# A change to a kernel

A Trainium2 kernel in raw Bass. Each change is traced through the code before it is run; then its result is given, and at the end why.

## The inputs

From the reference program:

~~~python
kernel_name = 'mk_gnn_resnorm_d2_gnn_r32_baa2d3'
~~~

The reference program's inputs, by name, type and shape:

~~~text
x: float32 [3125, 128]
src: int32 [100000]
dst: int32 [100000]
edge_attr_16: float32 [100000, 16]
edge_attr_16_n2: float32 [100000, 16]
L0_gnn_Wq: float32 [128, 64]
L0_gnn_Wang_k: float32 [128, 16]
L0_gnn_Wlin_k: float32 [128, 64]
L0_gnn_W1k: float32 [16, 64]
L0_gnn_b1k: float32 [64]
L0_gnn_W2k: float32 [64, 64]
L0_gnn_Wang_v: float32 [128, 16]
L0_gnn_Wlin_v: float32 [128, 128]
L0_gnn_W1v: float32 [16, 64]
L0_gnn_b1v: float32 [64]
L0_gnn_W2v: float32 [64, 128]
L0_gnn_Wdot: float32 [8, 8]
L0_gnn_Wout: float32 [128, 128]
L1_gnn_W1: float32 [3, 128, 128]
L1_gnn_b1: float32 [3, 128]
L1_gnn_W2: float32 [3, 128, 128]
L1_gnn_b2: float32 [3, 128]
L1_gnn_gamma: float32 [3, 128]
L1_gnn_beta: float32 [3, 128]
~~~

## The kernel

This version passes the check below. Parts that the changes do not touch are left out, as marked.

~~~python
from contextlib import ExitStack
import concourse.bass as bass
from concourse import mybir
F32 = mybir.dt.float32
F16 = mybir.dt.float16
I32 = mybir.dt.int32
BF16 = mybir.dt.bfloat16
ALU = mybir.AluOpType
ACT = mybir.ActivationFunctionType
AX_X = mybir.AxisListType.X
def gnn(nc, x, src, dst, edge_attr, edge_sh, Wq, Wang_k, Wlin_k, W1k, b1k, W2k, Wang_v, Wlin_v, W1v, b1v, W2v,
        Wdot, Wout, L_W1, L_b1, L_W2, L_b2, L_gamma, L_beta, out):
    N, D = x.shape
    E = src.shape[0]
    A = edge_attr.shape[1]
    HID = W1k.shape[1]
    DK = W2k.shape[1]
    HD = Wdot.shape[0]
    H = DK // HD
    DVH = D // H
    L = L_W1.shape[0]
    P = 125
    NB = N // P
    T = E // P
    G = 4
    GE = G * P
    IT = E // (2 * GE)
    CH = 10
    CE = E // CH
    CT = T // CH
    CG = (E // GE) // CH
    CHH = CH * H
    NC = E // GE
    SK = 4
    WA = 20
    NWA = -(-N // WA)
    RA = NC + NWA - 1
    SA = 2 * NC
    QA = SA // SK
    RB = NC + NB - 1
    SB = -(-RB // 16) * 16
    QB = SB // SK
    PW = NB * WA
    GW = 500 // WA
    BIG = -1.0e30
    W = D + H
    NG = [(g, min(4, NB - g)) for g in range(0, NB, 4)]
    assert N == NB * P and E == IT * 2 * GE and RA <= SA and QA <= 128 and E == CH * CE and GW * WA == 4 * P
    ctx = ExitStack()
    with ctx:
        def sb(name, shape, dt=F32):
            return ctx.enter_context(nc.sbuf_tensor(name, shape, dt))
        def sem(name):
            return ctx.enter_context(nc.semaphore(name))
        def dram(name, shape, dt=F32):
            return nc.dram_tensor(name, shape, dt, kind="Internal").ap()
# ... lines 57 to 59 left out
        DUMMY = 4
        adj = dram("adj", (NWA + DUMMY, P, PW), BF16)
        adj_res = dram("adj_res", (NWA + DUMMY, P, PW), BF16)
# ... lines 63 to 74 left out
        Wlk = sb("Wlk", [D, DK])
        Wlv = sb("Wlv", [D, D])
        W1c = sb("W1c", [2 * A, 2 * HID])
        W2kb = sb("W2kb", [2 * HID, DK])
        W2vb = sb("W2vb", [2 * HID, D])
        b1c = sb("b1c", [2 * HID, 1])
        Wang_pad = sb("Wang_pad", [D, 2, 2 * A])
        WangT = sb("WangT", [2 * A, 2, D])
# ... lines 83 to 96 left out
        goal = sb("goal", [1, SA], I32)
# ... lines 98 to 103 left out
        flag_i = sb("flag_i", [1, 2], I32)
        flag_col = sb("flag_col", [100, 1])
        x_nm = sb("x_nm", [P, NB, D])
        idx_src = sb("idx_src", [P, 2, G], I32)
        idx_dst = sb("idx_dst", [P, 2, G], I32)
        es = sb("es", [P, 2, G, 2, A])
        ring = sb("ring", [P, 16, D])
        xg = ring[:, 0:2 * G, :]
        qg = ring[:, 2 * G:3 * G, :].rearrange("p a (b d) -> p (a b) d", b=2)
        radk = sb("radk", [P, 2, G, DK])
        radv = sb("radv", [P, 2, G, D])
        kt = sb("kt", [P, 2, G, DK])
        vo = sb("vo", [P, 2, G, D])
        alpha_em = sb("alpha_em", [P, T * H])
        bufA = sb("bufA", [128, CE])
        bufR = sb("bufR", [128, CE])
# ... lines 120 to 122 left out
        rest = bufA[0:P, GW * PW // 2:GW * PW // 2 + 8 * D].rearrange("p (s e) -> p s e", s=2)
        parts = bufP[0:P, 0:NB * 3 * D].rearrange("p (b w f) -> p b w f", b=NB, w=3)
        yk, yv, hidT = (bufA[:, k * 2 * GE:(k + 1) * 2 * GE].rearrange("p (q e) -> p q e", q=2) for k in range(3))
        al = bufA[0:CHH, :]
        run = bufR[0:CHH, :]
        pen = bufP[0:CHH, 0:CE + 1]
        dst_s = sb("dst_s", [CHH, 1], I32)
# ... lines 130 to 137 left out
        cnt_bf = bufR[0:P, 3500:4000].bitcast(BF16).rearrange("p (s c) -> p s c", s=2)
        cnt_res = bufR[0:P, 4000:4500].bitcast(BF16).rearrange("p (s c) -> p s c", s=2)
# ... lines 140 to 146 left out
        ends = sb("ends", [CHH, 4])
# ... lines 148 to 156 left out
        bank = [ctx.enter_context(nc.psum_tensor(f"bank{i}", [128, 512], F32)) for i in range(8)]
        def rows(buf, n, k):
            return buf[0:n, k * SK * GE:(k + 1) * SK * GE].rearrange("s (k e) -> s k e", k=SK)
# ... lines 160 to 175 left out
        s_idx = [sem(f"s_idx{q}") for q in range(2)]
        s_es = [sem(f"s_es{q}") for q in range(2)]
        s_gx = [sem(f"s_gx{q}") for q in range(2)]
        s_gq = [sem(f"s_gq{q}") for q in range(2)]
        s_vst = [sem(f"s_vst{q}") for q in range(2)]
        s_T, s_gk, s_gv, s_hid, s_E = sem("s_T"), sem("s_gk"), sem("s_gv"), sem("s_hid"), sem("s_E")
        s_sTc, s_xTc, s_hidc, s_radc = sem("s_sTc"), sem("s_xTc"), sem("s_hidc"), sem("s_radc")
        s_y, s_v, s_t1, s_t2, s_al, s_vfree = (sem("s_y"), sem("s_v"), sem("s_t1"), sem("s_t2"), sem("s_al"),
                                               sem("s_vfree"))
        s_afree, s_st = sem("s_afree"), sem("s_st")
        s_pad, s_relaid = sem("s_pad"), sem("s_relaid")
        s_halo, s_dsts, s_alT, s_alc = sem("s_halo"), sem("s_dsts"), sem("s_alT"), sem("s_alc")
        s_endsd, s_endT, s_carT, s_rowE = sem("s_endsd"), sem("s_endT"), sem("s_carT"), sem("s_rowE")
        s_sub, s_exp, s_eT, s_eTc = sem("s_sub"), sem("s_exp"), sem("s_eT"), sem("s_eTc")
        s_vld = [sem(f"s_vld{u}") for u in range(4)]
        s_oh, s_sc, s_mm, s_acc, s_ready = sem("s_oh"), sem("s_sc"), sem("s_mm"), sem("s_acc"), sem("s_ready")
        s_deg0, s_deg, s_degT, s_flag, s_flagT = sem("s_deg0"), sem("s_deg"), sem("s_degT"), sem("s_flag"), sem("s_flagT")
        s_keepr, s_keepT, s_goal = sem("s_keepr"), sem("s_keepT"), sem("s_goal")
        s_ohA, s_bm, s_cnt, s_cbf, s_cres = sem("s_ohA"), sem("s_bm"), sem("s_cnt"), sem("s_cbf"), sem("s_cres")
        s_adst = [sem(f"s_adst{k}") for k in range(2)]
        s_arst = [sem(f"s_arst{k}") for k in range(2)]
# ... lines 197 to 203 left out
        s_out = sem("s_out")
        def done(g):
            return g + 3
        def one_ago(g):
            return g + 2
        def two_ago(g):
            return g + 1
        PASS_A = [s_T, s_hid, s_E, s_sTc, s_xTc, s_hidc, s_radc, s_y, s_al]
        NA = [(d * GW, min(GW, NWA - d * GW)) for d in range(-(-NWA // GW))]
        NGRP = len(NG)
        assert len(NA) == NGRP
        LG = [(l, d) for l in range(L) for d in range(NGRP)]
        block = ctx.enter_context(nc.Block())
        @block.sync
        def _(sp):
            with nc.allow_non_contiguous_dma(reason="one value for each chunk"):
                sp.dma_start(first_dst[:, :], dst.rearrange("(o c e) -> o c e", o=1, e=GE)[:, :, 0]).then_inc(s_fd, 16)
            sp.wait_ge(s_deg0, 1)
            sp.dma_start(deg0.bitcast(I32), dst.rearrange("(p e) -> p e", p=100)).then_inc(s_deg, 16)
            sp.dma_start(deg1.bitcast(I32)[0:99, :], dst[256:256 + 99000].rearrange("(p e) -> p e", p=99)).then_inc(s_deg, 16)
            sp.dma_start(deg1.bitcast(I32)[99:100, 0:E - 99256], dst[99256:E].rearrange("(p e) -> p e", p=1)).then_inc(s_deg, 16)
            sp.dma_start(x_nm[:, :, :], x.rearrange("(b p) f -> p b f", p=P)).then_inc(s_x, 16)
            sp.wait_ge(s_zero, 1)
            loads = [(Wq_sb[:, :], Wq), (Wlk[:, :], Wlin_k), (Wlv[:, :], Wlin_v),
                     (W1c[0:A, 0:HID], W1k), (W1c[0:A, HID:], W1v), (W2kb[0:HID, :], W2k), (W2vb[HID:, :], W2v),
                     (b1c[0:HID, :], b1k.rearrange("(a b) -> a b", b=1)),
                     (b1c[HID:, :], b1v.rearrange("(a b) -> a b", b=1)),
                     (Wang_pad[:, 0, A:], Wang_k), (Wang_pad[:, 1, A:], Wang_v)]
# ... lines 232 to 255 left out
            v_v = v_table.rearrange("(i q p j) f -> i q p (j f)", p=P, q=2, j=G)
            def one(view, i):
                return view[bass.ds(i, 1)] if not isinstance(i, int) else view[i:i + 1]
            def load(i, q):
                sp.dma_start(idx_src[:, q, :], one(src_v, i)[0, q]).then_inc(s_idx[q], 16)
                sp.dma_start(idx_dst[:, q, :], one(dst_v, i)[0, q]).then_inc(s_idx[q], 16)
                sp.dma_start(es[:, q, :, 0, :], one(ea_v, i)[0, q]).then_inc(s_es[q], 16)
                sp.dma_start(es[:, q, :, 1, :], one(sh_v, i)[0, q]).then_inc(s_es[q], 16)
            def store(i, q):
                sp.wait_ge(s_v, 2 * i + q + 1)
                sp.sem_inc(s_pad, 1)
                sp.dma_start(one(v_v, i)[0, q], vo[:, q, :, :].rearrange("p j f -> p (j f)")).then_inc(s_vst[q], 16)
            def stored(i):
                for q in range(2):
                    sp.wait_ge(s_vst[q], 16 * i + 16)
                    sp.sem_inc(s_vfree, 1)
            def put(n, k):
                w = sp.value_load(goal[0:1, bass.ds(n, 1)], min_val=0, max_val=NWA + DUMMY - 1)
                sp.wait_ge(s_cbf, n + 2)
                sp.sem_inc(s_pad, 1)
                sp.dma_start(adj[bass.ds(w, 1)][0], cnt_bf[:, k, :]).then_inc(s_adst[k], 16)
                with sp.If(over):
                    sp.wait_ge(s_cres, n + 1)
                    sp.sem_inc(s_pad, 1)
                    sp.dma_start(adj_res[bass.ds(w, 1)][0], cnt_res[:, k, :]).then_inc(s_arst[k], 16)
                sp.sem_inc(s_pad, 1)
            def put_done(i, k, m):
                sp.wait_ge(s_adst[k], 32 * i + 16 * m + 16)
                sp.sem_inc(s_pad, 1)
                with sp.If(over):
                    sp.wait_ge(s_arst[k], 32 * i + 16 * m + 16)
                    sp.sem_inc(s_pad, 1)
                sp.sem_inc(s_afree, 1)
            sp.wait_ge(s_goal, 1)
            sp.wait_ge(s_flag, 1)
            over = sp.value_load(flag_i[0:1, 0:1], min_val=0, max_val=1)
            sp.sem_inc(s_vfree, 2)
            sp.sem_inc(s_afree, 2)
            for q in range(2):
                load(0, q)
            with sp.Fori(0, IT - 1) as i:
                for q in range(2):
                    g = 2 * i + q
                    sp.wait_ge(s_gx[q], 16 * G * (i + 1))
                    sp.wait_ge(s_gq[q], 16 * G * (i + 1))
                    sp.sem_inc(s_pad, 1)
                    sp.wait_ge(s_T, done(g))
                    sp.sem_inc(s_pad, 1)
                    load(i + 1, q)
                    put(4 * i + 2 * q, 0)
                    put(4 * i + 2 * q + 1, 1)
                    store(i, q)
                    put_done(i, 0, q)
                    put_done(i, 1, q)
                stored(i)
            for q in range(2):
                put(4 * (IT - 1) + 2 * q, 0)
                put(4 * (IT - 1) + 2 * q + 1, 1)
                store(IT - 1, q)
                put_done(IT - 1, 0, q)
                put_done(IT - 1, 1, q)
            stored(IT - 1)
            sp.wait_ge(s_halo, 1)
            sp.wait_ge(s_al, 2 * IT + 2)
            dview = bufR[0:CHH, :].bitcast(I32)
            for c in range(CH):
                sp.dma_start(dview[c * H:(c + 1) * H, :], dst[c * CE:(c + 1) * CE].partition_broadcast(H)).then_inc(s_dsts, 16)
                if c < CH - 1:
                    sp.dma_start(dst_s[c * H:(c + 1) * H, :], dst[(c + 1) * CE:(c + 1) * CE + 1].partition_broadcast(H)).then_inc(s_dsts, 16)
            v_c = v_table.rearrange("(c p j) f -> c p (j f)", p=P, j=G)
            with sp.Fori(0, SB // 4) as i:
                for u in range(4):
                    c = sp.value_load(walkB[0:1, 0, bass.ds(4 * i + u, 1)], min_val=0, max_val=NC - 1)
                    sp.wait_ge(s_sc, 4 * i + u + 1)
                    sp.sem_inc(s_pad, 1)
                    sp.dma_start(ring[:, 4 * u:4 * u + 4, :].rearrange("p j f -> p (j f)"), v_c[bass.ds(c, 1)][0]).then_inc(s_vld[u], 16)
            def residue(n):
                w0, nw = NA[n % NGRP]
                with sp.If(over):
                    sp.wait_ge(s_main, n + 1)
                    sp.dma_start(adj_sb[n % 2][:, 0:nw, :], adj_res[w0:w0 + nw].rearrange("w p c -> p w c")).then_inc(s_ares, 16)
                sp.sem_inc(s_pad, 1)
            for n, (l, d) in enumerate(LG):
# ... lines 339 to 343 left out
                else:
                    sp.wait_ge(s_ready, 1)
                sp.dma_start(adj_sb[n % 2][:, 0:nw, :], adj[w0:w0 + nw].rearrange("w p c -> p w c")).then_inc(s_ald[n % 2], 16)
                if n >= 1:
                    residue(n - 1)
# ... lines 349 to 354 left out
        def _(pool):
            pool.memset(ident[:, :], 0.0).then_inc(s_ident0, 1)
            pool.wait_ge(s_ident0, 1)
            pool.affine_select(out=ident[:, :], in_=ident[:, :], compare_op=ALU.not_equal, fill=1.0, base=0,
                               pattern=[[-1, 128]], channel_multiplier=1).then_inc(s_ident, 1)
            pool.iota(iota_i[:, :], pattern=[[1, P]], base=0, channel_multiplier=0).then_inc(s_iota, 1)
            pool.iota(iota_pair_i[:, :], pattern=[[1, PW]], base=0, channel_multiplier=0).then_inc(s_iota, 1)
            for k, q in enumerate((QA, QB)):
                pool.iota(step_i[k][:, :], pattern=[[q, SK]], base=0, channel_multiplier=1).then_inc(s_iota, 1)
            pool.iota(chunk_i[:, :], pattern=[[1, NC]], base=0, channel_multiplier=0).then_inc(s_iota, 1)
            pool.iota(dummy_i[:, :], pattern=[[0, SA // DUMMY], [1, DUMMY]], base=NWA, channel_multiplier=0).then_inc(s_iota, 1)
            pool.wait_ge(s_steps, 1)
            for rws, table, ci in ((srcR, src, c_i[0]), (dstR, dst, c_i[0]), (dstRB, dst, c_i[1])):
                for k in range(SK):
                    pool.indirect_dma_start(rws[:, k, :].bitcast(I32), None, table.rearrange("(c e) -> c e", e=GE),
                                            bass.IndirectOffsetOnAxis(ap=ci[:, k:k + 1], axis=0)).then_inc(s_rows, 16)
            pool.wait_ge(s_qst, 16)
            with pool.Fori(0, IT) as i:
                for q in range(2):
                    g = 2 * i + q
                    pool.wait_ge(s_idx[q], 32 * i + 32)
                    pool.wait_ge(s_T, two_ago(g))
                    pool.wait_ge(s_al, two_ago(g))
                    pool.sem_inc(s_pad, 1)
                    for j in range(G):
                        pool.indirect_dma_start(xg[:, q * G + j, :], None, x,
                                                bass.IndirectOffsetOnAxis(ap=idx_src[:, q, j:j + 1], axis=0)).then_inc(s_gx[q], 16)
                    for j in range(G):
                        pool.indirect_dma_start(qg[:, q * G + j, :], None, q_table,
                                                bass.IndirectOffsetOnAxis(ap=idx_dst[:, q, j:j + 1], axis=0)).then_inc(s_gq[q], 16)
        @block.scalar
        def _(act):
            for s in (s_sTc, s_xTc, s_hidc, s_radc):
                act.sem_inc(s, 2)
            act.wait_ge(s_wangT, 1)
            act.copy(WangT[:, :, :], bank[7][0:2 * A, 0:2 * D].rearrange("p (w f) -> p w f", w=2)).then_inc(s_wang, 1)
            for k, (g, m) in enumerate(NG):
                act.wait_ge(s_xnT, k + 1)
                act.copy(fT[:, g * P:(g + m) * P], bank[k % 2][:, 0:m * P]).then_inc(s_xn, 1)
            for k, (g, m) in enumerate(NG):
                act.wait_ge(s_qT, k + 1)
                act.copy(h1T[0:DK, g * P:(g + m) * P], bank[2 + k % 2][0:DK, 0:m * P]).then_inc(s_qTc, 1)
            def copies(g, q):
                act.wait_ge(s_T, done(g))
                act.wait_ge(s_hid, two_ago(g))
                act.copy(sT[:, q, :], bank[1][0:2 * A, 0:GE]).then_inc(s_sTc, 1)
                act.wait_ge(s_y, two_ago(g))
                act.copy(xT[:, q, :], bank[0][:, 0:GE]).then_inc(s_xTc, 1)
            def relu(g, q):
                act.wait_ge(s_hid, done(g))
                act.wait_ge(s_E, two_ago(g))
                act.activation(hidT[:, q, :], bank[1][:, 0:GE], ACT.Relu, bias=b1c[:, 0:1]).then_inc(s_hidc, 1)
            def rads(g, q):
                act.wait_ge(s_E, done(g))
                act.wait_ge(s_al, two_ago(g))
                act.copy(radk[:, q, :, :], bank[5][0:P, 256:512].rearrange("p (j k) -> p j k", j=G))
                act.copy(radv[:, q, :, :], bank[7][0:P, :].rearrange("p (j k) -> p j k", j=G)).then_inc(s_radc, 1)
            def narrow(n, k):
                act.wait_ge(s_cnt, n + 2)
                act.wait_ge(s_afree, n + 1)
                act.copy(cnt_bf[:, k, :], cnt[:, k, :]).then_inc(s_cbf, 1)
            act.sem_inc(s_cbf, 1)
            with act.Fori(0, IT) as i:
                for q in range(2):
                    g = 2 * i + q
                    copies(g, q)
                    relu(g, q)
                    narrow(2 * g, 0)
                    rads(g, q)
                    narrow(2 * g + 1, 1)
            for k in range(0, CG):
                if k % 2 == 1:
                    act.wait_ge(s_alT, k + 1)
# ... lines 428 to 431 left out
            base = {"nf": 0}
            def features():
                for k, (g, m) in enumerate(NG):
                    act.wait_ge(s_nfT, base["nf"] + k + 1)
                    act.copy(fT[:, g * P:(g + m) * P], bank[k % 2][:, 0:m * P]).then_inc(s_nfc, 1)
                base["nf"] += len(NG)
            def root(n, sd, var, scale):
                act.wait_ge(s_var, n)
                act.activation(sd, var, ACT.Sqrt, bias=eps[0:sd.shape[0], 0:1], scale=scale).then_inc(s_sd, 1)
            features()
            root(1, st25[:, 2, :], st25[:, 1, :], 1.0 / D)
            for k, (g, m) in enumerate(NG):
                act.wait_ge(s_nfT, NGRP + k + 1)
                act.copy(fT[:, g * P:(g + m) * P], bank[k % 2][:, 0:m * P]).then_inc(s_nfc, 1)
            def split(n, g, m, of):
                act.copy(parts[:, g:g + m, 0, :], of).then_inc(s_hi, 1)
                act.wait_ge(s_r1, n + 1)
                act.copy(parts[:, g:g + m, 1, :], rest[:, n % 2, 0:m * D].rearrange("p (b f) -> p b f", b=m)).then_inc(s_mid, 1)
            for k, (g, m) in enumerate(NG):
                act.wait_ge(s_ready, 1)
# ... lines 452 to 467 left out
        def _(pe):
# ... lines 469 to 474 left out
            pe.matmul(bank[5][0:QA, 0:2 * NC], lhsT=ones[:, 0:QA], rhs=start_row[:, :, :].rearrange("o w c -> o (w c)"),
                      start=True, stop=True).then_inc(s_startB, 1)
            pe.wait_ge(s_degT, 1)
            pe.transpose(bank[6][0:1, 0:100], flag_col[:, :], ident[0:100, 0:100]).then_inc(s_flagT, 1)
# ... lines 479 to 489 left out
            for k, (g, m) in enumerate(NG):
# ... lines 491 to 493 left out
                pe.matmul(bank[2 + k % 2][0:DK, 0:m * P], lhsT=Wq_sb[:, :], rhs=fT[:, g * P:(g + m) * P],
                          start=True, stop=True).then_inc(s_qT, 1)
            pe.wait_ge(s_qTc, len(NG))
            for k, g in enumerate(range(0, NB, 8)):
# ... lines 498 to 515 left out
            pe.wait_ge(s_keepr, 1)
            pe.matmul(bank[6][0:P, 0:SA], lhsT=ones[:, 0:P], rhs=keep_row[:, :], start=True, stop=True).then_inc(s_keepT, 1)
            pe.wait_ge(s_goal, 1)
            def turn(i, q, g):
                pe.wait_ge(s_gx[q], 16 * G * i + 16 * G)
                pe.wait_ge(s_es[q], 32 * i + 32)
                pe.wait_ge(s_xTc, one_ago(g))
                pe.wait_ge(s_hidc, one_ago(g))
                for j in range(G):
                    pe.transpose(bank[1][0:2 * A, j * P:(j + 1) * P], es[:, q, j, :, :].rearrange("p w a -> p (w a)"),
                                 ident[0:P, 0:P])
                for j in range(G):
                    mm = pe.transpose(bank[0][:, j * P:(j + 1) * P], xg[:, q * G + j, :], ident[0:P, 0:P])
                mm.then_inc(s_T, 1)
            def features(q, g):
                pe.wait_ge(s_sTc, done(g))
                pe.wait_ge(s_y, one_ago(g))
                for w in range(2):
                    pe.matmul(bank[2 + w][:, 0:GE], lhsT=WangT[:, w, :], rhs=sT[:, q, :], start=True, stop=True)
                pe.wait_ge(s_hidc, one_ago(g))
                pe.matmul(bank[1][:, 0:GE], lhsT=W1c[:, :], rhs=sT[:, q, :], start=True, stop=True).then_inc(s_hid, 1)
            def edges(q, g):
                pe.wait_ge(s_y, done(g))
                pe.wait_ge(s_hidc, done(g))
                pe.wait_ge(s_al, one_ago(g))
                pe.wait_ge(s_radc, one_ago(g))
                for j in range(G):
                    e = slice(j * P, (j + 1) * P)
                    pe.matmul(bank[5][0:P, 256 + j * DK:256 + (j + 1) * DK], lhsT=hidT[:, q, e], rhs=W2kb[:, :], start=True, stop=True)
                    pe.matmul(bank[7][0:P, j * D:(j + 1) * D], lhsT=hidT[:, q, e], rhs=W2vb[:, :], start=True, stop=True)
                    pe.matmul(bank[5][0:P, j * DK:(j + 1) * DK], lhsT=yk[:, q, e], rhs=Wlk[:, :], start=True, stop=True)
                    mm = pe.matmul(bank[6][0:P, j * D:(j + 1) * D], lhsT=yv[:, q, e], rhs=Wlv[:, :], start=True, stop=True)
                mm.then_inc(s_E, 1)
            def count(n, k):
                pe.wait_ge(s_ohA, n + 1)
                pe.wait_ge(s_cnt, n + 1)
                for j in range(G):
                    mm = pe.matmul(bank[4][0:P, 0:PW], lhsT=ohl[:, k, j, :], rhs=ohp[:, k, j, :], start=(j == 0), stop=(j == G - 1))
                mm.then_inc(s_bm, 1)
            with pe.Fori(0, IT) as i:
                for q in range(2):
                    g = 2 * i + q
                    turn(i, q, g)
                    features(q, g)
                    count(2 * g, 0)
                    edges(q, g)
                    count(2 * g + 1, 1)
            pe.wait_ge(s_relaid, 1)
            for k in range(CG):
                if k >= 2:
# ... lines 566 to 593 left out
            def transposed(k0):
                pe.wait_ge(s_nm, k0)
                for k, (g, m) in enumerate(NG):
                    if k >= 2:
                        pe.wait_ge(s_nfc, base["nf"] + k - 1)
                    for b in range(m):
                        mm = pe.transpose(bank[k % 2][:, b * P:(b + 1) * P], tmp[:, (g + b) * D:(g + b + 1) * D], ident[0:P, 0:P])
                    mm.then_inc(s_nfT, 1)
                base["nf"] += len(NG)
                pe.wait_ge(s_nfc, base["nf"])
# ... lines 604 to 619 left out
            pe.wait_ge(s_nfc, 2 * NGRP)
            pe.wait_ge(s_flag, 1)
            over = pe.value_load(flag_i[0:1, 0:1], min_val=0, max_val=1)
            def products(n, first):
                d = n % NGRP
                o = bank[n % 2][:, 0:NA[d][1] * WA]
                cols = adj_sb[n % 2][:, 0:NA[d][1], :].rearrange("p w (b n) -> p b w n", b=NB)
                for b in range(NB):
                    for w in range(3):
                        mm = pe.matmul(o, lhsT=parts[:, b, w, :], rhs=cols[:, b], start=first and b == 0 and w == 0,
                                       stop=False)
                return mm
            def close(n):
                d = n % NGRP
                return pe.matmul(bank[n % 2][:, 0:NA[d][1] * WA], lhsT=zero_bf[0:P, :],
                                 rhs=adj_sb[n % 2][:, 0:NA[d][1], 0:WA], start=False, stop=True)
            def mlp1(l, k):
                g, m = NG[k]
                pe.wait_ge(s_hT, l * NGRP + k + 1)
                if k >= 2:
                    pe.wait_ge(s_m1c, l * NGRP + k - 1)
                pe.matmul(bank[2 + k % 2][:, 0:m * P], lhsT=LW1[:, l, :], rhs=fT[:, g * P:(g + m) * P], start=True, stop=True).then_inc(s_m1, 1)
            def mlp2(l, k):
                g, m = NG[k]
                pe.wait_ge(s_m1c, l * NGRP + k + 1)
                if k >= 2:
                    pe.wait_ge(s_m2c, l * NGRP + k - 1)
                pe.matmul(bank[4 + k % 2][:, 0:m * P], lhsT=LW2[:, l, :], rhs=h1T[:, g * P:(g + m) * P], start=True, stop=True).then_inc(s_m2, 1)
            for l in range(L):
                pe.wait_ge(s_parts, (l + 1) * NGRP)
                for d in range(NGRP):
                    n = l * NGRP + d
                    pe.wait_ge(s_ald[n % 2], 16 * (n // 2) + 16)
                    if n >= 2:
                        pe.wait_ge(s_hT, n - 1)
                    products(n, True).then_inc(s_main, 1)
                    with pe.If(over):
                        pe.wait_ge(s_ares, 16 * n + 16)
# ... lines 658 to 674 left out
        def _(dve):
            chain = [0]
            def link(ins):
                chain[0] += 1
                ins.then_inc(s_d, 1)
                dve.wait_ge(s_d, chain[0])
# ... lines 681 to 688 left out
            dve.memset(keep_row[:, :], 0.0)
            dve.memset(deg1, 0.0).then_inc(s_deg0, 1)
            dve.memset(W1c[:, :], 0.0)
            dve.memset(W2kb[:, :], 0.0)
            dve.memset(W2vb[:, :], 0.0)
            dve.memset(Wang_pad[:, :, :], 0.0)
            dve.memset(eps[:, :], 1e-5)
            dve.memset(ones[:, :], 1.0)
# ... lines 697 to 702 left out
            C = 12582912.0
            def window(o, of, size, k):
                link(dve.tensor_scalar(o, of, (size - 1) / 2.0, 1.0 / size, ALU.subtract, ALU.mult))
                link(dve.tensor_scalar(o, o, C, None, ALU.add))
                link(dve.tensor_scalar(o, o, C, None, ALU.subtract))
# ... lines 708 to 732 left out
            for k, g in enumerate(range(0, NB, 8)):
                m = min(8, NB - g)
                dve.wait_ge(s_qn, k + 1)
                dve.tensor_copy(qn[:, g * DK:(g + m) * DK], bank[4][0:P, 0:m * DK]).then_inc(s_qnc, 1)
            dve.wait_ge(s_rows, 16 * 3 * SK)
            for k in range(SK):
# ... lines 739 to 767 left out
            def gated(q, g):
                dve.wait_ge(s_xTc, done(g))
                dve.wait_ge(s_hid, done(g))
                dve.wait_ge(s_E, two_ago(g))
                dve.tensor_tensor(yk[:, q, :], xT[:, q, :], bank[2][:, 0:GE], ALU.mult)
                dve.tensor_tensor(yv[:, q, :], xT[:, q, :], bank[3][:, 0:GE], ALU.mult).then_inc(s_y, 1)
            def finish(i, q, g):
                dve.wait_ge(s_radc, done(g))
                dve.tensor_tensor(kt[:, q, :, :], radk[:, q, :, :],
                                  bank[5][0:P, 0:256].rearrange("p (j k) -> p j k", j=G), ALU.mult).then_inc(s_t1, 1)
                dve.wait_ge(s_vfree, g + 1)
                dve.tensor_tensor(vo[:, q, :, :], radv[:, q, :, :],
                                  bank[6][0:P, :].rearrange("p (j k) -> p j k", j=G), ALU.mult).then_inc(s_v, 1)
                dve.wait_ge(s_gq[q], 16 * G * i + 16 * G)
                dve.wait_ge(s_t1, g + 1)
                dve.tensor_tensor(kt[:, q, :, :], kt[:, q, :, :], qg[:, q * G:(q + 1) * G, :], ALU.mult).then_inc(s_t2, 1)
                dve.wait_ge(s_t2, g + 1)
                dve.reduce_sum(alpha_em[:, bass.ds(g * (G * H), G * H)],
                               kt[:, q, :, :].rearrange("p j (h k) -> p (j h) k", h=H), axis=AX_X).then_inc(s_al, 1)
            def mark(n, k):
                dve.wait_ge(s_bm, n + 1)
                for j in range(G):
                    dve.tensor_scalar(ohl[:, k, j, :], iota_p[0:P, :], loA[:, bass.ds(n, 1), j], None, ALU.is_equal)
                    m = dve.tensor_scalar(ohp[:, k, j, :], iota_pair[0:P, :], pairA[:, bass.ds(n, 1), j], None, ALU.is_equal)
                m.then_inc(s_ohA, 1)
            def take(n, k):
                dve.wait_ge(s_bm, n + 3)
                dve.wait_ge(s_cbf, n)
                dve.wait_ge(s_cnt, n + 1)
                dve.scalar_tensor_tensor(out=cnt[:, k, :], in0=cnt[:, 1 - k, :], scalar=keep[:, bass.ds(n, 1)],
                                         in1=bank[4][0:P, 0:PW], op0=ALU.mult, op1=ALU.add).then_inc(s_cnt, 1)
                with dve.If(over):
                    dve.wait_ge(s_cbf, n + 2)
                    dve.wait_ge(s_cnt, n + 2)
                    dve.tensor_tensor(cnt_res[:, k, :], cnt[:, k, :], cnt_bf[:, k, :], ALU.subtract).then_inc(s_cres, 1)
                dve.sem_inc(s_pad, 1)
            over = dve.value_load(flag_i[0:1, 0:1], min_val=0, max_val=1)
            link(dve.memset(cnt, 0.0))
            mark(0, 0)
            with dve.Fori(0, IT) as i:
                for q in range(2):
                    g = 2 * i + q
                    gated(q, g)
                    mark(2 * g + 1, 1)
                    take(2 * g, 0)
                    finish(i, q, g)
                    mark(2 * g + 2, 0)
                    take(2 * g + 1, 1)
            dve.wait_ge(s_al, 2 * IT + 2)
            dve.wait_ge(s_afree, SA + 2)
            dve.wait_ge(s_bm, SA + 2)
            dve.tensor_copy(relaid.rearrange("p (t c h) -> p t c h", c=CH, h=H),
                            alpha_em[:, :].rearrange("p (c t h) -> p t c h", c=CH, h=H)).then_inc(s_relaid, 1)
# ... lines 821 to 835 left out
            FIRST, LAST, INNER, LINK = range(4)
# ... lines 837 to 843 left out
            def part(row, c):
                return row[:, c * H:(c + 1) * H]
# ... lines 846 to 865 left out
            def prepare(i, u):
                st = 4 * i + u
                dve.wait_ge(s_mm, st + 1)
                for j in range(G):
                    dve.tensor_scalar(oh[:, u % 2, j, :], iota_row[0:P, :], dstB[:, bass.ds(st, 1), j], None, ALU.is_equal)
                c = dve.value_load(walkB[0:1, 0, bass.ds(st, 1)], min_val=0, max_val=NC - 1)
                e = alpha_em[:, bass.ds(c * (G * H), G * H)].rearrange("p (j h) -> p j h", j=G)
                dve.tensor_copy(gs[:, u % 2, :, D:W], e)
                dve.wait_ge(s_vld[u], 16 * i + 16)
                dve.tensor_tensor(gs[:, u % 2, :, 0:D].rearrange("p j (h v) -> p j h v", h=H),
                                  ring[:, 4 * u:4 * u + 4, :].rearrange("p j (h v) -> p j h v", h=H),
                                  e.unsqueeze(3).to_broadcast([P, G, H, D // H]), ALU.mult).then_inc(s_sc, 1)
            def add(i, u):
                st = 4 * i + u
                b = dve.value_load(walkB[0:1, 1, bass.ds(st, 1)], min_val=0, max_val=NB - 1)
                dve.wait_ge(s_acc, st + 2)
                dve.wait_ge(s_mm, st + 3)
                o = acc[:, bass.ds(b, 1), :]
                dve.tensor_tensor(o, bank[u % 2][0:P, 0:W].unsqueeze(1), o, ALU.add).then_inc(s_acc, 1)
# ... lines 885 to 891 left out
            def blocks(a):
                return a.rearrange("p (b f) -> p b f", b=NB)
            def spread(a):
                return a.unsqueeze(2).to_broadcast([P, NB, D])
            def layernorm(n, y, o):
                sq = bufR[0:P, 2 * N:2 * N + NB * D]
                link(dve.reduce_sum(st25[:, 0, :], blocks(y), axis=AX_X))
                link(dve.tensor_scalar(st25[:, 0, :], st25[:, 0, :], -1.0 / D, None, ALU.mult))
                link(dve.tensor_tensor(blocks(y), blocks(y), spread(st25[:, 0, :]), ALU.add))
                link(dve.tensor_tensor(sq, y, y, ALU.mult))
                dve.reduce_sum(st25[:, 1, :], blocks(sq), axis=AX_X).then_inc(s_var, 1)
                dve.wait_ge(s_sd, n)
                link(dve.reciprocal(st25[:, 3, :], st25[:, 2, :]))
                dve.tensor_tensor(o, blocks(y), spread(st25[:, 3, :]), ALU.mult).then_inc(s_ready, 1)
# ... lines 906 to 920 left out
            def split(n, g, m, of):
                r = rest[:, n % 2, 0:m * D].rearrange("p (b f) -> p b f", b=m)
                dve.wait_ge(s_hi, n + 1)
                dve.tensor_tensor(r, of, parts[:, g:g + m, 0, :], ALU.subtract).then_inc(s_r1, 1)
                dve.wait_ge(s_mid, n + 1)
                return dve.tensor_tensor(parts[:, g:g + m, 2, :], r, parts[:, g:g + m, 1, :], ALU.subtract)
# ... lines 927 to 965 left out
_INS = ['x', 'src', 'dst', 'edge_attr_16', 'edge_attr_16_n2', 'L0_gnn_Wq', 'L0_gnn_Wang_k', 'L0_gnn_Wlin_k', 'L0_gnn_W1k',
        'L0_gnn_b1k', 'L0_gnn_W2k', 'L0_gnn_Wang_v', 'L0_gnn_Wlin_v', 'L0_gnn_W1v', 'L0_gnn_b1v', 'L0_gnn_W2v', 'L0_gnn_Wdot',
        'L0_gnn_Wout', 'L1_gnn_W1', 'L1_gnn_b1', 'L1_gnn_W2', 'L1_gnn_b2', 'L1_gnn_gamma', 'L1_gnn_beta']
_OUTS = [((3125, 128), 'float32')]
def kernel(**inputs):
# ... lines 971 to 976 left out
    for name in _INS:
        a = _np.ascontiguousarray(inputs[name])
        arrays[f"in_{name}_dram"] = a
        args.append(nc.dram_tensor(f"in_{name}_dram", a.shape, _mybir.dt.from_np(a.dtype), kind="ExternalInput").ap())
    for i, (shape, dtype) in enumerate(_OUTS):
        dt = _mybir.dt.from_np(_np.dtype(dtype))
        args.append(nc.dram_tensor(f"out_{i}_dram", shape, dt, kind="ExternalOutput").ap())
# ... lines 984 to 987 left out
~~~

## The check

Each version is built for the chip and then run in the instruction-level simulator with its race detector on. The run must end, and the outputs must be finite and agree with the reference within bounds. A version can fail by a data race, a semaphore race, a deadlock, NaN or inf, wrong values, a read of memory that it has not written, or a refusal by the build. The simulator fills memory that was never written with NaN and refuses most reads of bytes that still belong to an earlier tile. The race detector takes semaphore waits and drains, with what follows from them, as order. Queue order serves between TensorE's matmuls and transposes, except in the row-tile case below; on another engine it does not order a compute instruction's write after an earlier compute instruction's read, whatever the distance. It also counts as data races, when nothing orders them, two engines on one PSUM bank and 32-partition quadrant, reads included; two matmuls from different row tiles of one tiling mode into one bank and quadrant; and two Pool instructions in which different Q7 cores both read or both write the same 16 partitions, the cores being counted from each operand's start partition. A wait on an engine's compute instruction covers its earlier compute instructions. Most reads of SBUF or PSUM bytes last written under another tensor's name are refused, padding included.

## Change 1, to the kernel above

~~~diff
--- before.py
+++ after.py
@@ -75,8 +75,7 @@
         Wlk = sb("Wlk", [D, DK])
         Wlv = sb("Wlv", [D, D])
         W1c = sb("W1c", [2 * A, 2 * HID])
-        W2kb = sb("W2kb", [2 * HID, DK])
-        W2vb = sb("W2vb", [2 * HID, D])
+        W2c = sb("W2c", [2 * HID, DK + D])
         b1c = sb("b1c", [2 * HID, 1])
         Wang_pad = sb("Wang_pad", [D, 2, 2 * A])
         WangT = sb("WangT", [2 * A, 2, D])
@@ -104,16 +103,15 @@
         flag_i = sb("flag_i", [1, 2], I32)
         flag_col = sb("flag_col", [100, 1])
         x_nm = sb("x_nm", [P, NB, D])
-        idx_src = sb("idx_src", [P, 2, G], I32)
-        idx_dst = sb("idx_dst", [P, 2, G], I32)
+        idx_src = sb("idx_src", [P, NC * G], I32)
+        idx_dst = sb("idx_dst", [P, NC * G], I32)
+        idx_slot = sb("idx_slot", [P, 2, 2 * G], I32)
         es = sb("es", [P, 2, G, 2, A])
         ring = sb("ring", [P, 16, D])
         xg = ring[:, 0:2 * G, :]
         qg = ring[:, 2 * G:3 * G, :].rearrange("p a (b d) -> p (a b) d", b=2)
-        radk = sb("radk", [P, 2, G, DK])
-        radv = sb("radv", [P, 2, G, D])
+        rad = sb("rad", [P, 2, G, DK + D])
         kt = sb("kt", [P, 2, G, DK])
-        vo = sb("vo", [P, 2, G, D])
         alpha_em = sb("alpha_em", [P, T * H])
         bufA = sb("bufA", [128, CE])
         bufR = sb("bufR", [128, CE])
@@ -123,6 +121,7 @@
         rest = bufA[0:P, GW * PW // 2:GW * PW // 2 + 8 * D].rearrange("p (s e) -> p s e", s=2)
         parts = bufP[0:P, 0:NB * 3 * D].rearrange("p (b w f) -> p b w f", b=NB, w=3)
         yk, yv, hidT = (bufA[:, k * 2 * GE:(k + 1) * 2 * GE].rearrange("p (q e) -> p q e", q=2) for k in range(3))
+        vo = bufA[0:P, 3000:3000 + 2 * G * D].rearrange("p (q j f) -> p q j f", q=2, j=G)
         al = bufA[0:CHH, :]
         run = bufR[0:CHH, :]
         pen = bufP[0:CHH, 0:CE + 1]
@@ -182,12 +181,14 @@
         s_sTc, s_xTc, s_hidc, s_radc = sem("s_sTc"), sem("s_xTc"), sem("s_hidc"), sem("s_radc")
         s_y, s_v, s_t1, s_t2, s_al, s_vfree = (sem("s_y"), sem("s_v"), sem("s_t1"), sem("s_t2"), sem("s_al"),
                                                sem("s_vfree"))
+        s_cnt0 = sem("s_cnt0")
         s_afree, s_st = sem("s_afree"), sem("s_st")
         s_pad, s_relaid = sem("s_pad"), sem("s_relaid")
         s_halo, s_dsts, s_alT, s_alc = sem("s_halo"), sem("s_dsts"), sem("s_alT"), sem("s_alc")
         s_endsd, s_endT, s_carT, s_rowE = sem("s_endsd"), sem("s_endT"), sem("s_carT"), sem("s_rowE")
         s_sub, s_exp, s_eT, s_eTc = sem("s_sub"), sem("s_exp"), sem("s_eT"), sem("s_eTc")
         s_vld = [sem(f"s_vld{u}") for u in range(4)]
+        s_cp = sem("s_cp")
         s_oh, s_sc, s_mm, s_acc, s_ready = sem("s_oh"), sem("s_sc"), sem("s_mm"), sem("s_acc"), sem("s_ready")
         s_deg0, s_deg, s_degT, s_flag, s_flagT = sem("s_deg0"), sem("s_deg"), sem("s_degT"), sem("s_flag"), sem("s_flagT")
         s_keepr, s_keepT, s_goal = sem("s_keepr"), sem("s_keepT"), sem("s_goal")
@@ -208,7 +209,8 @@
             return g + 2
         def two_ago(g):
             return g + 1
-        PASS_A = [s_T, s_hid, s_E, s_sTc, s_xTc, s_hidc, s_radc, s_y, s_al]
+        def pair_bank(b):
+            return bank[5 + 2 * b][0:P, :].rearrange("p (j c) -> p j c", j=2)
         NA = [(d * GW, min(GW, NWA - d * GW)) for d in range(-(-NWA // GW))]
         NGRP = len(NG)
         assert len(NA) == NGRP
@@ -225,7 +227,7 @@
             sp.dma_start(x_nm[:, :, :], x.rearrange("(b p) f -> p b f", p=P)).then_inc(s_x, 16)
             sp.wait_ge(s_zero, 1)
             loads = [(Wq_sb[:, :], Wq), (Wlk[:, :], Wlin_k), (Wlv[:, :], Wlin_v),
-                     (W1c[0:A, 0:HID], W1k), (W1c[0:A, HID:], W1v), (W2kb[0:HID, :], W2k), (W2vb[HID:, :], W2v),
+                     (W1c[0:A, 0:HID], W1k), (W1c[0:A, HID:], W1v), (W2c[0:HID, 0:DK], W2k), (W2c[HID:, DK:], W2v),
                      (b1c[0:HID, :], b1k.rearrange("(a b) -> a b", b=1)),
                      (b1c[HID:, :], b1v.rearrange("(a b) -> a b", b=1)),
                      (Wang_pad[:, 0, A:], Wang_k), (Wang_pad[:, 1, A:], Wang_v)]
@@ -256,9 +258,11 @@
             v_v = v_table.rearrange("(i q p j) f -> i q p (j f)", p=P, q=2, j=G)
             def one(view, i):
                 return view[bass.ds(i, 1)] if not isinstance(i, int) else view[i:i + 1]
-            def load(i, q):
-                sp.dma_start(idx_src[:, q, :], one(src_v, i)[0, q]).then_inc(s_idx[q], 16)
-                sp.dma_start(idx_dst[:, q, :], one(dst_v, i)[0, q]).then_inc(s_idx[q], 16)
+            def load_idx(i, q):
+                at = bass.ds((2 * i + q) * G, G)
+                sp.dma_start(idx_src[:, at], one(src_v, i)[0, q]).then_inc(s_idx[q], 16)
+                sp.dma_start(idx_dst[:, at], one(dst_v, i)[0, q]).then_inc(s_idx[q], 16)
+            def load_es(i, q):
                 sp.dma_start(es[:, q, :, 0, :], one(ea_v, i)[0, q]).then_inc(s_es[q], 16)
                 sp.dma_start(es[:, q, :, 1, :], one(sh_v, i)[0, q]).then_inc(s_es[q], 16)
             def store(i, q):
@@ -269,51 +273,22 @@
                 for q in range(2):
                     sp.wait_ge(s_vst[q], 16 * i + 16)
                     sp.sem_inc(s_vfree, 1)
-            def put(n, k):
-                w = sp.value_load(goal[0:1, bass.ds(n, 1)], min_val=0, max_val=NWA + DUMMY - 1)
-                sp.wait_ge(s_cbf, n + 2)
-                sp.sem_inc(s_pad, 1)
-                sp.dma_start(adj[bass.ds(w, 1)][0], cnt_bf[:, k, :]).then_inc(s_adst[k], 16)
-                with sp.If(over):
-                    sp.wait_ge(s_cres, n + 1)
-                    sp.sem_inc(s_pad, 1)
-                    sp.dma_start(adj_res[bass.ds(w, 1)][0], cnt_res[:, k, :]).then_inc(s_arst[k], 16)
-                sp.sem_inc(s_pad, 1)
-            def put_done(i, k, m):
-                sp.wait_ge(s_adst[k], 32 * i + 16 * m + 16)
-                sp.sem_inc(s_pad, 1)
-                with sp.If(over):
-                    sp.wait_ge(s_arst[k], 32 * i + 16 * m + 16)
-                    sp.sem_inc(s_pad, 1)
-                sp.sem_inc(s_afree, 1)
-            sp.wait_ge(s_goal, 1)
-            sp.wait_ge(s_flag, 1)
-            over = sp.value_load(flag_i[0:1, 0:1], min_val=0, max_val=1)
             sp.sem_inc(s_vfree, 2)
-            sp.sem_inc(s_afree, 2)
             for q in range(2):
-                load(0, q)
+                load_idx(0, q)
+                load_es(0, q)
             with sp.Fori(0, IT - 1) as i:
                 for q in range(2):
-                    g = 2 * i + q
-                    sp.wait_ge(s_gx[q], 16 * G * (i + 1))
-                    sp.wait_ge(s_gq[q], 16 * G * (i + 1))
+                    sp.wait_ge(s_idx[q], 32 * i + 32)
                     sp.sem_inc(s_pad, 1)
-                    sp.wait_ge(s_T, done(g))
+                    load_idx(i + 1, q)
+                    sp.wait_ge(s_T, done(2 * i + q))
                     sp.sem_inc(s_pad, 1)
-                    load(i + 1, q)
-                    put(4 * i + 2 * q, 0)
-                    put(4 * i + 2 * q + 1, 1)
+                    load_es(i + 1, q)
                     store(i, q)
-                    put_done(i, 0, q)
-                    put_done(i, 1, q)
                 stored(i)
             for q in range(2):
-                put(4 * (IT - 1) + 2 * q, 0)
-                put(4 * (IT - 1) + 2 * q + 1, 1)
                 store(IT - 1, q)
-                put_done(IT - 1, 0, q)
-                put_done(IT - 1, 1, q)
             stored(IT - 1)
             sp.wait_ge(s_halo, 1)
             sp.wait_ge(s_al, 2 * IT + 2)
@@ -322,6 +297,8 @@
                 sp.dma_start(dview[c * H:(c + 1) * H, :], dst[c * CE:(c + 1) * CE].partition_broadcast(H)).then_inc(s_dsts, 16)
                 if c < CH - 1:
                     sp.dma_start(dst_s[c * H:(c + 1) * H, :], dst[(c + 1) * CE:(c + 1) * CE + 1].partition_broadcast(H)).then_inc(s_dsts, 16)
+            sp.wait_ge(s_flag, 1)
+            over = sp.value_load(flag_i[0:1, 0:1], min_val=0, max_val=1)
             v_c = v_table.rearrange("(c p j) f -> c p (j f)", p=P, j=G)
             with sp.Fori(0, SB // 4) as i:
                 for u in range(4):
@@ -375,13 +352,16 @@
                     pool.wait_ge(s_idx[q], 32 * i + 32)
                     pool.wait_ge(s_T, two_ago(g))
                     pool.wait_ge(s_al, two_ago(g))
+                    pool.tensor_copy(idx_slot[:, q, 0:G], idx_src[:, bass.ds(g * G, G)])
+                    pool.tensor_copy(idx_slot[:, q, G:2 * G], idx_dst[:, bass.ds(g * G, G)]).then_inc(s_cp, 1)
+                    pool.wait_ge(s_cp, g + 1)
                     pool.sem_inc(s_pad, 1)
                     for j in range(G):
                         pool.indirect_dma_start(xg[:, q * G + j, :], None, x,
-                                                bass.IndirectOffsetOnAxis(ap=idx_src[:, q, j:j + 1], axis=0)).then_inc(s_gx[q], 16)
+                                                bass.IndirectOffsetOnAxis(ap=idx_slot[:, q, j:j + 1], axis=0)).then_inc(s_gx[q], 16)
                     for j in range(G):
                         pool.indirect_dma_start(qg[:, q * G + j, :], None, q_table,
-                                                bass.IndirectOffsetOnAxis(ap=idx_dst[:, q, j:j + 1], axis=0)).then_inc(s_gq[q], 16)
+                                                bass.IndirectOffsetOnAxis(ap=idx_slot[:, q, G + j:G + j + 1], axis=0)).then_inc(s_gq[q], 16)
         @block.scalar
         def _(act):
             for s in (s_sTc, s_xTc, s_hidc, s_radc):
@@ -407,21 +387,59 @@
             def rads(g, q):
                 act.wait_ge(s_E, done(g))
                 act.wait_ge(s_al, two_ago(g))
-                act.copy(radk[:, q, :, :], bank[5][0:P, 256:512].rearrange("p (j k) -> p j k", j=G))
-                act.copy(radv[:, q, :, :], bank[7][0:P, :].rearrange("p (j k) -> p j k", j=G)).then_inc(s_radc, 1)
-            def narrow(n, k):
+                for b in range(2):
+                    r = act.copy(rad[:, q, 2 * b:2 * b + 2, :], pair_bank(b)[:, :, 0:DK + D])
+                r.then_inc(s_radc, 1)
+            over = {}
+            def put(n, k):
+                w = act.value_load(goal[0:1, bass.ds(n, 1)], min_val=0, max_val=NWA + DUMMY - 1)
+                act.wait_ge(s_cbf, n + 2)
+                act.sem_inc(s_pad, 1)
+                act.dma_start(adj[bass.ds(w, 1)][0], cnt_bf[:, k, :]).then_inc(s_adst[k], 16)
+                with act.If(over["reg"]):
+                    act.wait_ge(s_cres, n + 1)
+                    act.sem_inc(s_pad, 1)
+                    act.dma_start(adj_res[bass.ds(w, 1)][0], cnt_res[:, k, :]).then_inc(s_arst[k], 16)
+                act.sem_inc(s_pad, 1)
+            act.wait_ge(s_goal, 1)
+            act.wait_ge(s_flag, 1)
+            over["reg"] = act.value_load(flag_i[0:1, 0:1], min_val=0, max_val=1)
+            act.sem_inc(s_cbf, 1)
+            act.wait_ge(s_cnt0, 1)
+            for k in range(2):
+                act.dma_start(adj[NWA + 2 + k], cnt_bf[:, k, :]).then_inc(s_adst[k], 16)
+                act.dma_start(adj_res[NWA + 2 + k], cnt_res[:, k, :]).then_inc(s_arst[k], 16)
+            def slot(i, q, first, last):
+                g = 2 * i + q
+                relu(g, q)
+                if not first:
+                    narrow_put(2 * g - 1, 1, g - 1)
+                if not last:
+                    copies(g + 1, 1 - q)
+                narrow_put(2 * g, 0, g)
+                rads(g, q)
+            def narrow_put(n, k, m):
                 act.wait_ge(s_cnt, n + 2)
-                act.wait_ge(s_afree, n + 1)
+                act.wait_ge(s_adst[k], 16 * m + 16)
                 act.copy(cnt_bf[:, k, :], cnt[:, k, :]).then_inc(s_cbf, 1)
-            act.sem_inc(s_cbf, 1)
-            with act.Fori(0, IT) as i:
+                put(n, k)
+            copies(0, 0)
+            slot(0, 0, True, False)
+            slot(0, 1, False, False)
+            with act.Fori(1, IT - 1) as i:
                 for q in range(2):
-                    g = 2 * i + q
-                    copies(g, q)
-                    relu(g, q)
-                    narrow(2 * g, 0)
-                    rads(g, q)
-                    narrow(2 * g + 1, 1)
+                    slot(i, q, False, False)
+            slot(IT - 1, 0, False, False)
+            slot(IT - 1, 1, False, True)
+            narrow_put(SA - 1, 1, NC - 1)
+            for k in range(2):
+                act.wait_ge(s_adst[k], 16 * NC + 16)
+                act.wait_ge(s_arst[k], 16)
+            with act.If(over["reg"]):
+                for k in range(2):
+                    act.wait_ge(s_arst[k], 16 * NC + 16)
+                act.sem_inc(s_pad, 1)
+            act.sem_inc(s_afree, 1)
             for k in range(0, CG):
                 if k % 2 == 1:
                     act.wait_ge(s_alT, k + 1)
@@ -541,9 +559,8 @@
                 pe.wait_ge(s_radc, one_ago(g))
                 for j in range(G):
                     e = slice(j * P, (j + 1) * P)
-                    pe.matmul(bank[5][0:P, 256 + j * DK:256 + (j + 1) * DK], lhsT=hidT[:, q, e], rhs=W2kb[:, :], start=True, stop=True)
-                    pe.matmul(bank[7][0:P, j * D:(j + 1) * D], lhsT=hidT[:, q, e], rhs=W2vb[:, :], start=True, stop=True)
-                    pe.matmul(bank[5][0:P, j * DK:(j + 1) * DK], lhsT=yk[:, q, e], rhs=Wlk[:, :], start=True, stop=True)
+                    pe.matmul(pair_bank(j // 2)[:, j % 2, 0:DK + D], lhsT=hidT[:, q, e], rhs=W2c[:, :], start=True, stop=True)
+                    pe.matmul(pair_bank(j // 2)[:, j % 2, DK + D:], lhsT=yk[:, q, e], rhs=Wlk[:, :], start=True, stop=True)
                     mm = pe.matmul(bank[6][0:P, j * D:(j + 1) * D], lhsT=yv[:, q, e], rhs=Wlv[:, :], start=True, stop=True)
                 mm.then_inc(s_E, 1)
             def count(n, k):
@@ -552,14 +569,20 @@
                 for j in range(G):
                     mm = pe.matmul(bank[4][0:P, 0:PW], lhsT=ohl[:, k, j, :], rhs=ohp[:, k, j, :], start=(j == 0), stop=(j == G - 1))
                 mm.then_inc(s_bm, 1)
-            with pe.Fori(0, IT) as i:
+            def slot(i, q, last):
+                g = 2 * i + q
+                features(q, g)
+                count(2 * g, 0)
+                if not last:
+                    turn(i + q, 1 - q, g + 1)
+                edges(q, g)
+                count(2 * g + 1, 1)
+            turn(0, 0, 0)
+            with pe.Fori(0, IT - 1) as i:
                 for q in range(2):
-                    g = 2 * i + q
-                    turn(i, q, g)
-                    features(q, g)
-                    count(2 * g, 0)
-                    edges(q, g)
-                    count(2 * g + 1, 1)
+                    slot(i, q, False)
+            slot(IT - 1, 0, False)
+            slot(IT - 1, 1, True)
             pe.wait_ge(s_relaid, 1)
             for k in range(CG):
                 if k >= 2:
@@ -689,8 +712,7 @@
             dve.memset(keep_row[:, :], 0.0)
             dve.memset(deg1, 0.0).then_inc(s_deg0, 1)
             dve.memset(W1c[:, :], 0.0)
-            dve.memset(W2kb[:, :], 0.0)
-            dve.memset(W2vb[:, :], 0.0)
+            dve.memset(W2c[:, :], 0.0)
             dve.memset(Wang_pad[:, :, :], 0.0)
             dve.memset(eps[:, :], 1e-5)
             dve.memset(ones[:, :], 1.0)
@@ -773,10 +795,12 @@
                 dve.tensor_tensor(yv[:, q, :], xT[:, q, :], bank[3][:, 0:GE], ALU.mult).then_inc(s_y, 1)
             def finish(i, q, g):
                 dve.wait_ge(s_radc, done(g))
-                dve.tensor_tensor(kt[:, q, :, :], radk[:, q, :, :],
-                                  bank[5][0:P, 0:256].rearrange("p (j k) -> p j k", j=G), ALU.mult).then_inc(s_t1, 1)
+                for b in range(2):
+                    r = dve.tensor_tensor(kt[:, q, 2 * b:2 * b + 2, :], rad[:, q, 2 * b:2 * b + 2, 0:DK],
+                                          pair_bank(b)[:, :, DK + D:], ALU.mult)
+                r.then_inc(s_t1, 1)
                 dve.wait_ge(s_vfree, g + 1)
-                dve.tensor_tensor(vo[:, q, :, :], radv[:, q, :, :],
+                dve.tensor_tensor(vo[:, q, :, :], rad[:, q, :, DK:],
                                   bank[6][0:P, :].rearrange("p (j k) -> p j k", j=G), ALU.mult).then_inc(s_v, 1)
                 dve.wait_ge(s_gq[q], 16 * G * i + 16 * G)
                 dve.wait_ge(s_t1, g + 1)
@@ -790,7 +814,7 @@
                     dve.tensor_scalar(ohl[:, k, j, :], iota_p[0:P, :], loA[:, bass.ds(n, 1), j], None, ALU.is_equal)
                     m = dve.tensor_scalar(ohp[:, k, j, :], iota_pair[0:P, :], pairA[:, bass.ds(n, 1), j], None, ALU.is_equal)
                 m.then_inc(s_ohA, 1)
-            def take(n, k):
+            def take(n, k, m):
                 dve.wait_ge(s_bm, n + 3)
                 dve.wait_ge(s_cbf, n)
                 dve.wait_ge(s_cnt, n + 1)
@@ -799,22 +823,27 @@
                 with dve.If(over):
                     dve.wait_ge(s_cbf, n + 2)
                     dve.wait_ge(s_cnt, n + 2)
+                    dve.wait_ge(s_arst[k], 16 * m + 16)
                     dve.tensor_tensor(cnt_res[:, k, :], cnt[:, k, :], cnt_bf[:, k, :], ALU.subtract).then_inc(s_cres, 1)
                 dve.sem_inc(s_pad, 1)
             over = dve.value_load(flag_i[0:1, 0:1], min_val=0, max_val=1)
             link(dve.memset(cnt, 0.0))
+            dve.memset(cnt_bf, 0.0)
+            link(dve.memset(cnt_res, 0.0))
+            dve.sem_inc(s_cnt0, 1)
             mark(0, 0)
             with dve.Fori(0, IT) as i:
                 for q in range(2):
                     g = 2 * i + q
                     gated(q, g)
+                    take(2 * g, 0, g)
                     mark(2 * g + 1, 1)
-                    take(2 * g, 0)
+                    mark(2 * g + 2, 0)
                     finish(i, q, g)
-                    mark(2 * g + 2, 0)
-                    take(2 * g + 1, 1)
+                    take(2 * g + 1, 1, g)
             dve.wait_ge(s_al, 2 * IT + 2)
-            dve.wait_ge(s_afree, SA + 2)
+            dve.wait_ge(s_afree, 1)
+            dve.wait_ge(s_vfree, 2 * IT + 2)
             dve.wait_ge(s_bm, SA + 2)
             dve.tensor_copy(relaid.rearrange("p (t c h) -> p t c h", c=CH, h=H),
                             alpha_em[:, :].rearrange("p (c t h) -> p t c h", c=CH, h=H)).then_inc(s_relaid, 1)
~~~

### Trace

1. The hunks, in order.
 - W2kb and W2vb become W2c [128,192].
 - idx_src and idx_dst grow to [P,NC*G]; idx_slot is new.
 - radk and radv become rad. vo moves to bufA columns 3000:4024.
 - s_cnt0 and s_cp are added. PASS_A is removed; pair_bank maps b to bank 5 or 7.
 - SP: load is split in two, put and put_done leave, `over` is read later.
 - Pool: two copies into idx_slot with s_cp.
 - ACT: rads uses pair_bank, put moves here with priming DMAs, and the loop is rotated.
 - PE: turn runs one slot ahead, and edges uses W2c.
 - DVE: W2c memset, finish over banks 5 and 7, a wait in take, memsets of cnt_bf and cnt_res, reordered mark/take, new end waits.

2. Sizes. Banks and slices give P=125, G=4, GE=500, D=128, DK=64; the deg loads imply E=100000, so IT=100, NC=200, SA=400, NWA=157. pair_bank is [125,2,256]: 0:192 for the W2c product, 192:256 for yk@Wlk. The pieces fill one 2 KiB bank exactly. For edge group j, bank 5+2*(j//2) and half j%2 match `rad[:, q, 2*b:2*b+2, :]`. W2c is zeroed, then W2k fills rows 0:64, columns 0:64 and W2v fills rows 64:128, columns 64:192. The product is therefore [radial k | radial v], and vo reads `rad[..., DK:]`, 128 wide. Each matmul is a complete group with start=True on its own columns; by the Trainium skill's PSUM page, start clears bits and not data, so neighbours survive.

3. Does DVE's new read of bank 7 collide? finish(g) waits `s_radc >= done(g)`, placed on the second ACT copy, so both ACT reads are over. PE's edges(g+1) waits `s_al, one_ago(g+1)` = g+3, which follows finish(g). That wait covers bank 7 as well as 5 and 6. rad slot q is rewritten by rads(g+2) after s_al >= g+3, also sufficient.

4. Space: each idx tensor grows by 792*4=3168 B, idx_slot adds 64 B, and the old vo returns 4096 B; the net is about +2.3 KB. The total cannot be formed from the printed lines.

5. vo in bufA: yk, yv and hidT occupy 0:3000, vo 3000:4024, `rest` starts at 6250. Lines 120-122, 130-137 and 140-146 could name another user and are left out. Slot reuse: stored(i-1) brings s_vfree to 2+2i; finish(2i) needs 2i+1 and finish(2i+1) needs 2i+2. The last stored(99) reaches 202, which is the new `dve.wait_ge(s_vfree, 2 * IT + 2)`. Later writes of al, which follow relaid, therefore come after the last store has read vo.

6. Index path. SP writes columns (2i+q)*4 onward, each once, up to 799. It waits `s_idx[q] >= 32*i+32` before adding more to that semaphore. Pool waits the same value, then copies. Are idx_slot entries overwritten while a gather still reads them? At g, s_T >= g+1 means turn(g-2) finished, which waited for all x gathers of g-2; s_al >= g+1 means finish(g-2) finished, which waited s_gq. Both are complete. s_cp reaches g+1 after both copies, and the gathers follow that wait. Both copies start at partition 0, so each Q7 core keeps its own partitions.

7. es: load_es(i+1,q) waits s_T for 2i+q, whose turn consumed the slot. turn(g+1) now runs earlier, before edges(g). For turn(2i+3), SP must have passed store(i,0), which needs finish(2i). PE reaches that turn after features(2i+2), itself waiting s_y of 2i+1, and DVE gets there after finish(2i). For turn(2i+2), SP needs stored(i-1), hence finish(2i-1), long past. For turn(1), es and idx were loaded before the loop and Pool's waits for g=1 need only the primed value 2. Trip indices: q=0 gives turn(i,1,2i+1), q=1 gives turn(i+1,0,2i+2), and slot(99,1) has none.

8. turn(g+1) writes bank 1 before edges(g): it waits s_hidc >= g+3, so relu(g) has read bank 1, and s_xTc >= g+3, so xT of g has left bank 0. ACT does relu(g) ahead of copies(g+1), so no cycle. features(g+1) waits s_sTc of g+1 before overwriting bank 1.

9. Reordered counts. take(2g) waits s_bm 2g+3, which is count(2g); that needs mark(2g) from the preceding trip (mark(0,0) at first) and s_cnt 2g+1. It does not need mark(2g+1). mark(2g+2) needs s_bm 2g+3, already met. narrow_put(2g) needs s_cnt 2g+2, then rads(g) can run, then finish(g). take(2g+1) needs count(2g+1), which follows edges(g) and mark(2g+1). The chain moves.

10. With over=1: take(2g+1) waits s_cbf 2g+3, the copy of narrow_put(2g+1), in ACT slot g+1 after relu(g+1). relu(g+1) needs features(g+1): s_sTc of g+1 was given in ACT slot g, s_y one_ago is gated(g), s_hidc is relu(g). None needs DVE's next trip. For take(2g), ACT must first finish copies(g+1), whose turn(g+1) follows count(2g); Pool's gather for g+1 needs s_al of g-1. That closes too. For the last one, narrow_put(399) sits after slot(99,1).

11. DMA counts on ACT. Priming gives s_adst[k]=16. narrow_put(2g,0,g) waits 16g+16: the prime plus g puts. narrow_put(2g-1,1,g-1) waits 16g: the prime plus g-1 puts. The final wait is 3216 = 16+200*16. Only one DMA is outstanding per semaphore. s_arst is the same: take(n,k,m) waits 16m+16 before cnt_res is overwritten, and the put waits s_cres n+1. cnt_bf being overwritten while DVE subtracts is held off because put(n) waited s_cres n+1 before narrow(n+2).

12. Do the priming writes meet puts in adj[NWA+2+k]? dummy slots follow n mod 4; the first at NWA+2 is n=2, k=0, after s_adst[0] >= 32, and n=3 likewise for k=1. Its adj_res write follows DVE's s_arst wait. Priming reads cnt_bf and cnt_res after s_cnt0, raised after a linked memset that covers the preceding one. Those bytes, bufR 3500:4500, are touched earlier than before; DVE has by then needed `keep` from PE's last setup matmul. Lines 739-767, with any setup DMA use of that range, are left out.

13. Removed waits on SP: the later walkB read follows `s_al >= 202`, which covers earlier DVE work. adj loads come after relaid, after `s_afree >= 1`, after ACT's final s_adst and s_arst waits. ACT issues plain copies from SBUF to DRAM with no cast, allowed on its queue. PASS_A has no printed use.

14. Start: ACT waits s_goal, s_flag and s_cnt0 after its setup copies; it primed s_sTc, s_xTc, s_hidc and s_radc at the top, and s_cbf before the s_cnt0 wait. DVE reaches the memsets without a later ACT result in the printed lines.

15. Weighing: no printed line gives a fault. The riskiest access is vo in bufA, closed by the s_vfree wait at 202 at the end; next is the early memset of cnt_bf and cnt_res, partly dependent on hidden lines. The forecast is a pass, with the residual risk a data race around those aliases.

Verdict before the run: it passes the check (chance of passing: 82 in 100).

### Result

The version passed the check.

## Why change 1 passed

A near version failed with a semaphore race:

~~~text
SemaphoreRace: The program ends on core 0 but no engine of the core is ordered after these semaphore increments. Wait for each on core 0 before the program ends (a plain Pool drain also waits for Pool's own DMAs):
  semaphore $196 s_arst0: Activation (I-728) (incremented it to 16)
  semaphore $197 s_arst1: Activation (I-730) (incremented it to 16)
~~~

From that version to this one:

~~~diff
--- before.py
+++ after.py
@@ -435,4 +435,9 @@
             for k in range(2):
                 act.wait_ge(s_adst[k], 16 * NC + 16)
+                act.wait_ge(s_arst[k], 16)
+            with act.If(over["reg"]):
+                for k in range(2):
+                    act.wait_ge(s_arst[k], 16 * NC + 16)
+                act.sem_inc(s_pad, 1)
             act.sem_inc(s_afree, 1)
             for k in range(0, CG):
~~~

The easiest place to break is the pair of priming DMAs on Activation, `act.dma_start(adj_res[NWA + 2 + k], cnt_res[:, k, :]).then_inc(s_arst[k], 16)`. They run whatever `over` is. In the main loop, the only waits on `s_arst` are the DVE ones in `take`, `dve.wait_ge(s_arst[k], 16 * m + 16)`, and these stand inside `with dve.If(over)`. When that branch is not taken, nothing in the loop waits for either priming increment.

The near version had no wait on `s_arst` at the end of the loop. Its message names `s_arst0` and `s_arst1`, each "incremented it to 16", by Activation I-728 and I-730. A value of 16 fits priming alone, so the branch was likely not taken in that run.

This version adds the unconditional `act.wait_ge(s_arst[k], 16)`. It also adds `act.wait_ge(s_arst[k], 16 * NC + 16)` under `act.If(over["reg"])`: 16 from priming plus 16 for each of 200 puts, 3216. The second wait covers the last residual puts, which the removed `put_done` used to cover; that branch is likely not run here.

On a chip. No chip run of this version is shown, and a pass in the simulator leaves that open.

The trace in hindsight. The forecast was right. Step 11 came nearest: it counted 3216 for `s_adst` and said `s_arst` "is the same". Step 13 used the final `s_arst` waits only as order ahead of the adj loads. Neither step followed the path with `over` at 0, where the priming DMAs raise `s_arst` to 16 and the unconditional wait alone covers them, so the deciding line was touched but not reasoned out.

Steps 4, 5, 12 and 14 rested partly on lines left out. The pass settles, for the checker and these inputs, the doubts over space, over `vo` in `bufA` and over the early memsets of `cnt_bf` and `cnt_res`. It does not settle the branch with `over` at 1, which is likely not run.

To carry over. When a priming DMA outside a branch increments a semaphore whose other waits stand inside `If(over)`, trace both values of the flag to the end of the program and check that each path waits for every increment, the last ones included.
